# A change to a kernel

A Trainium2 kernel in raw Bass. Each change is traced through the code before it is run; then its result is given, and at the end why.

## The inputs

From the reference program:

~~~python
kernel_name = 'mk_decoder_preln_d2_seqx_r8_d6f03a'
~~~

The reference program's inputs, by name, type and shape:

~~~text
x: float32 [32, 56, 128]
ctx_1024: float32 [32, 1500, 128]
L0_attn_Wq: float32 [128, 128]
L0_attn_Wk: float32 [128, 128]
L0_attn_Wv: float32 [128, 128]
L0_attn_rel_table: float32 [255, 16]
L0_attn_gamma: float32 [128]
L0_attn_beta: float32 [128]
L0_xattn_Wq: float32 [128, 1024]
L0_xattn_bq: float32 [1024]
L0_xattn_Wk: float32 [128, 1024]
L0_xattn_bk: float32 [1024]
L0_xattn_Wv: float32 [128, 1024]
L0_xattn_bv: float32 [1024]
L0_xattn_Wo: float32 [1024, 128]
L0_xattn_bo: float32 [128]
L0_ffn_Wg: float32 [128, 8]
L0_ffn_W1: float32 [8, 128, 512]
L0_ffn_b1: float32 [8, 512]
L0_ffn_W2: float32 [8, 512, 128]
L0_ffn_b2: float32 [8, 128]
L1_attn_k1: float32 [16, 128]
L1_attn_k2: float32 [16, 128]
L1_attn_k3: float32 [16, 128]
L1_attn_a1: float32 [16, 64, 1]
L1_attn_a2: float32 [16, 64, 1]
L1_attn_b1: float32 [16, 64, 1]
L1_attn_b2: float32 [16, 64, 1]
L1_attn_c: float32 [16, 64, 1]
L1_attn_value_weight: float32 [16, 128, 64]
L1_attn_output_weight: float32 [16, 128, 64]
L1_xattn_Wq: float32 [128, 128]
L1_xattn_Wk: float32 [128, 128]
L1_xattn_Wv: float32 [128, 128]
L1_xattn_Wo: float32 [128, 128]
L1_ffn_shared_gate: float32 [256, 128]
L1_ffn_shared_up: float32 [256, 128]
L1_ffn_shared_down: float32 [128, 256]
L1_ffn_gate_w: float32 [8, 128, 256]
L1_ffn_up_w: float32 [8, 128, 256]
L1_ffn_down_w: float32 [8, 256, 128]
L1_ffn_router_w: float32 [8, 128]
L1_ffn_routing_bias: float32 [8]
~~~

## The kernel

This version passes the check below. Parts that the changes do not touch are left out, as marked.

~~~python
import numpy as np
import concourse.bass as bass
from contextlib import ExitStack
from concourse import mybir
ALU = mybir.AluOpType
ACT = mybir.ActivationFunctionType
F32 = mybir.dt.float32
BF16 = mybir.dt.bfloat16
F16 = mybir.dt.float16
AX = mybir.AxisListType.X
B, S, D, H = 32, 56, 128, 16
NT = 16
TP = NT * 128
SK = 1500
KT, NK = 125, 12
# ... lines 16 to 20 left out
    def wait_ge(self, sem, n):
        if self.had.get(id(sem), 0) < n:
            self.had[id(sem)] = n
            self.e.wait_ge(sem, n)
class Signal:
    def __init__(self, sem, base, step):
        self.sem, self.base, self.step = sem, base, step
# ... lines 28 to 35 left out
def decoder(nc, a, out):
    with ExitStack() as ctx:
# ... lines 38 to 40 left out
        def signal(name, total, step=1):
            if name not in sems:
                sems[name] = [ctx.enter_context(nc.semaphore(name)), 0]
            s = Signal(sems[name][0], sems[name][1], step)
            sems[name][1] += total * step
            return s
        ps = ctx.enter_context(nc.psum_tensor("ps", [128, 8, 512], F32))
        XR = sb("XR", [128, NT, D])
        ident = sb("ident", [128, 128])
        XT = [sb("XT0", [128, TP]), sb("XT1", [128, TP])]
        ARENA = sb("ARENA", [128, ARENA_WORDS])
# ... lines 52 to 57 left out
        def mem(n, dt=F32):
            w = n if dt == F32 else (n + 1) // 2
            place["used"] += w
            assert place["used"] <= ARENA_WORDS, place["used"]
            o = place["used"] - w if place["low"] else ARENA_WORDS - place["used"]
            v = ARENA[:, o:o + w]
            return v if dt == F32 else v.bitcast(dt)
# ... lines 65 to 75 left out
        def ln_power(e, w, k, t):
            w.wait_ge(*half_set(1))
            w.wait_ge(*ln_eps(16 * k + t + 1))
            e.tensor_tensor(rs[:, t:t + 1], rs[:, t:t + 1], mhalf[:, 0:1], ALU.pow).then_inc(ln_inv.sem, 1)
# ... lines 80 to 98 left out
        def final_dve(e, w, k, t):
            ln_stats(e, w, k, t)
            if t:
                ln_scale(e, w, k, t - 1)
            if t == NT - 1:
                ln_scale(e, w, k, t)
        def final_pe(e, w, k, t, free):
            if t:
                ln_turn(e, w, k, t - 1, 7, free)
            if t == NT - 1:
                ln_turn(e, w, k, t, 7, free)
        def final_act(e, w, k, t):
            if t:
                ln_copy(e, w, k, t - 1, 7)
            if t == NT - 1:
                ln_copy(e, w, k, t, 7)
        free = [None] * 8
# ... lines 116 to 136 left out
        def l0_attn():
            wq, wk, wv = mem(128), mem(128), mem(128)
            gam, bet, hm, pm = mem(128), mem(128), mem(16), mem(128)
# ... lines 140 to 157 left out
            q_mm, k_mm, q_cp, k_cp = (signal(n, 4) for n in ("q_mm", "k_mm", "q_cp", "k_cp"))
            doubled, v_mm, v_cp = signal("doubled", 8), signal("v_mm", 8), signal("v_cp", 8)
            heads_p, heads_d, scored = signal("heads_p", 16), signal("heads_d", 16), signal("scored", 16)
            maxed, shifted, exped = signal("maxed", 16), signal("shifted", 16), signal("exped", 16)
            summed, inverted, divided = signal("summed", 16), signal("inverted", 16), signal("divided", 16)
            turned, biased, applied = signal("turned", 32), signal("biased", 32), signal("applied", 16)
            post_sum, post_var, post_eps, post_inv = (signal("post_" + n, 16) for n in ("sum", "var", "eps", "inv"))
            post_y, post_g, post_b, added = (signal(n, 16) for n in ("post_y", "post_g", "post_b", "added"))
            ring, at = 0, {}
# ... lines 167 to 171 left out
            def load(e, w):
# ... lines 173 to 180 left out
                for ap, f, lo, hi in rel_parts:
                    src = bass.AP(rt.tensor, (6 - ap) * 16 + 56 * (lo - 16 * ap), [[56, hi - lo], [112, 8], [1, 56]])
# ... lines 183 to 185 left out
            def pe(e, w):
# ... lines 187 to 209 left out
                for n in range(4):
                    bq, bk = 2 + 2 * (n % 2), 3 + 2 * (n % 2)
                    sl = slice(512 * n, 512 * n + 512)
# ... lines 213 to 387 left out
        def l0_xattn():
            wq, wk, wv = mem(1024), mem(1024), mem(1024)
            wo = mem(1024).rearrange("p (c n) -> p c n", c=8)
# ... lines 391 to 401 left out
            V = mem(8 * 1024).rearrange("p (b n) -> p b n", b=8)
# ... lines 403 to 418 left out
            q_mm, k_mm, q_cp, k_cp = (signal(n, 32) for n in ("q_mm", "k_mm", "q_cp", "k_cp"))
            v_mm, v_cp, v_cpa = signal("v_mm", 64), signal("v_cp", 32), signal("v_cpa", 32)
            scored, maxed, shifted, exped = (signal(n, 16) for n in ("scored", "maxed", "shifted", "exped"))
            summed, inverted, divided = signal("summed", 16), signal("inverted", 16), signal("divided", 16)
            turned, p_dve, p_act = signal("turned", 32), signal("p_dve", 16), signal("p_act", 16)
            applied, c_cp = signal("applied", 32), signal("c_cp", 32)
            projected, joined, added = signal("projected", 16), signal("joined", 16), signal("added", 16)
# ... lines 426 to 434 left out
            ring, at = 0, {}
# ... lines 436 to 642 left out
            def pool(e, w):
                w.wait_ge(*xb_cp(1))
                def add(t):
# ... lines 646 to 793 left out
        def l0_ffn():
# ... lines 795 to 822 left out
            x_pe, x_dve, x_act, x_pool, _ = experts(
# ... lines 824 to 933 left out
        def l1_attn():
# ... lines 935 to 957 left out
            v_mm, z_step, z_exp, v_cp, u_mul = (signal(n, c) for n, c in (("v_mm", 16), ("z_step", 48), ("z_exp", 16),
# ... lines 959 to 961 left out
            turned, o_cp, projected, joined = signal("turned", 32), signal("o_cp", 32), signal("projected", 16), signal("joined", 16)
# ... lines 963 to 973 left out
            def chore_dve(e, w, i):
                r, part = divmod(i, 3)
# ... lines 976 to 998 left out
            def chore_act(e, w, i):
                r, part = divmod(i, 3)
# ... lines 1001 to 1046 left out
            def dve(e, w):
                w.wait_ge(*total(4))
                e.tensor_scalar(P2, P2, 20.0, -20.0, ALU.min, ALU.max).then_inc(p2_clip.sem, 1)
                for t in range(NT + 1):
                    if t < NT:
# ... lines 1052 to 1073 left out
                        e.reciprocal(di, di).then_inc(d_step.sem, 1)
# ... lines 1075 to 1082 left out
                    if t:
                        w.wait_ge(*projected(t))
                        e.tensor_tensor(XR[:, t - 1, :], ps[:, 7, 0:128], XR[:, t - 1, :], ALU.add).then_inc(joined.sem, 1)
                        w.wait_ge(*joined(t))
                        final_dve(e, w, 4, t - 1)
                        stages[4].parts["chore_dve"](e, w, t - 1)
            def act(e, w):
                w.wait_ge(*p2_clip(3))
                e.activation(P2, P2, ACT.Exp, bias=0.0, scale=1.0).then_inc(p2_exp.sem, 1)
                for t in range(NT + 1):
                    if t < NT:
# ... lines 1094 to 1098 left out
                        w.wait_ge(*v_mm(t + 1))
                        e.copy(Vs[:, t % 2, :].rearrange("p (b n) -> p b n", b=2), ps[:, 0:2, :]).then_inc(v_cp.sem, 1)
# ... lines 1101 to 1103 left out
                    if u:
                        w.wait_ge(*projected(u))
                    for hf in range(2):
                        w.wait_ge(*turned(2 * u + hf + 1))
                        e.copy(OT[:, 4 * hf:4 * hf + 4, :], ps[:, 5 + hf, :].rearrange("p (c n) -> p c n", c=4)).then_inc(o_cp.sem, 1)
                    final_act(e, w, 4, u)
            def pool(e, w):
                for t in range(NT + 1):
                    if t < NT:
                        i = t % 2
                        zi = z[:, i, :]
                        w.wait_ge(*v_cp(t + 1))
# ... lines 1116 to 1120 left out
                        w.wait_ge(*o2_mul(t + 1))
                        e.tensor_tensor(O[:, i, :], O[:, i, :], O2, ALU.add).then_inc(o_add.sem, 1)
                    if t:
                        ln_power(e, w, 4, t - 1)
# ... lines 1125 to 1138 stand in the diff
            Qt = mem(512)
            Qh, Ql = mem(TP, BF16), mem(TP, BF16)
            QS = mem(4 * TP, BF16).rearrange("p (g n) -> p g n", g=4)
# ... lines 1142 to 1239 stand in the diff
                for dst, src in loads:
                    e.dma_start(dst, src).then_inc(c1_in.sem, 16)
# ... lines 1242 to 1251 stand in the diff
                    w.wait_ge(*q_split(s % 2 + 1))
                    for g in range(4):
                        e.dma_start(QS[32 * s:32 * s + 32, g, :], src[32 * g:32 * g + 32, :]).then_inc(qs_in.sem, 16)
                for step in order():
                    if step[0] == "split" and step[2] == 2:
# ... lines 1257 to 1271 stand in the diff
                    sl = slice(512 * n, 512 * n + 512)
                    w.wait_ge(*ln_out(64 + 4 * n + 4))
                    w.wait_ge(*free[0])
                    w.wait_ge(*free[1])
                    e.matmul(ps[:, 0, :], wq, xT[:, sl], start=True, stop=True)
                    e.matmul(ps[:, 1, :], wqr, xT[:, sl], start=True, stop=True).then_inc(q_mm.sem, 1)
# ... lines 1278 to 1321 stand in the diff
                        for h in range(2):
                            u = (2 * n + h) % 3
                            if free[u]:
# ... lines 1325 to 1382 stand in the diff
                    sl = slice(512 * n, 512 * n + 512)
                    w.wait_ge(*q_mm(n + 1))
                    e.tensor_tensor(v8(Q[:, sl]), v8(ps[:, 0, :]), bc(cq), ALU.mult).then_inc(q_step.sem, 1)
                    if n:
# ... lines 1387 to 1389 left out
                    e.tensor_tensor(Q[:, sl], Q[:, sl], Qt, ALU.add).then_inc(q_step.sem, 1)
                w.wait_ge(*q_step(12))
                e.tensor_copy(Qh, Q[:, :]).then_inc(q_split.sem, 1)
                w.wait_ge(*q_split(1))
# ... lines 1394 to 1422 stand in the diff
                        w.wait_ge(*shift_step(5 * b + 2))
                        e.tensor_tensor(mxl[0:112, :], mx8[0:112, :], mxh[0:112, :], ALU.subtract).then_inc(shift_step.sem, 1)
                        if b:
                            w.wait_ge(*shift_t(b))
                        w.wait_ge(*blank(4))
                        for k, src in enumerate((mxh, mxl)):
                            w.wait_ge(*shift_step(5 * b + 2 + k))
                            e.tensor_tensor(MS[0:112, :, 96:128].rearrange("p (g a) (j x) -> p g a j x", g=4, j=4)[:, :, :, :, k],
                                            src[0:112, :].rearrange("p (g a) -> p g a", g=4).unsqueeze(3).broadcast_to([112, 4, 2, 4]),
                                            cm[0:112].unsqueeze(1).broadcast_to([112, 4, 2, 4]), ALU.mult).then_inc(shift_step.sem, 1)
                    elif kind == "full":
                        if b >= 2:
# ... lines 1435 to 1497 stand in the diff
                        for h in range(2):
# ... lines 1499 to 1517 stand in the diff
                        w.wait_ge(*k_hi(3 * b + ch + 1))
                        e.tensor_tensor(Kl[:, sl], T1[:, ch % 2, :], Kh[:, sl], ALU.subtract).then_inc(k_lo.sem, 1)
                    elif kind == "mask":
                        w.wait_ge(*c1_in(len(loads)))
                        w.wait_ge(*blank(4))
                        w.wait_ge(*qs_in(12))
                        if b >= 2:
# ... lines 1525 to 1538 stand in the diff
            wr, rb = mem(8), mem(8)
            wg = mem(9 * 256).rearrange("p (e f) -> p e f", e=9)
            wu = mem(9 * 256).rearrange("p (e f) -> p e f", e=9)
# ... lines 1542 to 1549 left out
            loads = [(wr, a[p + "router_wT"]),
                     (rb, a[p + "routing_bias"].rearrange("(o n) -> o n", o=1).broadcast_to([128, 8])),
# ... lines 1552 to 1560 left out
            x_pe, x_dve, x_act, _, x_end = experts(
                xT, 9, 2, lambda x, c: wu[:, x, 128 * c:128 * c + 128], lambda x, c: wd[:, x, c, :], hT, W,
                None, lambda x, c: wg[:, x, 128 * c:128 * c + 128], sg, lambda x: x < 8, None, hidden_zero)
            def load(e, w):
                for dst, src in loads:
                    e.dma_start(dst, src).then_inc(f1_in.sem, 16)
# ... lines 1567 to 1575 left out
            def dve(e, w):
                w.wait_ge(*f1_in(len(loads)))
                w.wait_ge(*routed(1))
                e.tensor_tensor(L, ps[:, 0, 0:128].rearrange("p (t e) -> p t e", t=NT),
                                rb.unsqueeze(1).broadcast_to([128, NT, 8]), ALU.add).then_inc(logits.sem, 1)
                w.wait_ge(*logit_exp(1))
                e.tensor_scalar(L, L, 1.0, None, ALU.add).then_inc(logits.sem, 1)
                w.wait_ge(*logits(2))
                e.reciprocal(L, L).then_inc(logits.sem, 1)
                w.wait_ge(*logits(3))
                top2(e, w, L, (M1, M2), t1, t8, L2, rev, best, 0)
                e.tensor_tensor(t8, M1, M2, ALU.add).then_inc(weigh.sem, 1)
# ... lines 1588 to 1619 left out
        def on_sync(e):
# ... lines 1621 to 1627 left out
            for h in range(2):
                e.dma_start(ov[h], XR[64 * h:64 * h + S, :, :]).then_inc(stored.sem, 16)
# ... lines 1630 to 1653 left out
def constants():
    c = {}
    c["c_ident"] = np.eye(128, dtype=np.float32)
    p = np.arange(128)
    own = (p[:, None] % 32) // 8 == np.arange(4)[None, :]
    c["c_head"] = ((p[:, None] // 8 == np.arange(16)[None, :]) * 128.0 ** -0.5).astype(np.float32)
    c["c_par2"] = ((p[:, None] >= 56) == np.arange(2)[None, :]).astype(np.float32)
    c["c_parity"] = ((p[:, None] >= 56) == (p[None, :] // 8 % 2)).astype(np.float32)
# ... lines 1662 to 1671 stand in the diff
    c["c_causal"] = np.tile(np.where(np.arange(56)[None, :] <= q[:, None], 0.0, -1e10), (1, 8)).astype(np.float32)
    same = (p[:, None] // 64 == p[None, :] // 64) & valid[:, None] & valid[None, :]
    c["c_tri"] = (same & (p[:, None] <= p[None, :])).astype(np.float32)
    c["c_tristrict"] = (valid[:, None] & (p[:, None] < p[None, :])).astype(np.float32)
    c["c_rev"] = np.tile(8.0 - np.arange(8), (128, 1)).astype(np.float32)
    c["c_n"] = np.where(valid, np.linspace(0.0, 1.0, 56, dtype=np.float32)[np.minimum(q, 55)], 0)[:, None].astype(np.float32)
    inv = (1.0 / np.float32(10000.0) ** (np.arange(0, 8, 2, dtype=np.float32) / 8)).astype(np.float32)
    fr = np.outer(np.arange(SK, dtype=np.float32), inv).astype(np.float32)
    emb = np.concatenate([fr, fr], -1)
    cos, sin = np.cos(emb).T, np.sin(emb).T
    sgn = np.where(np.arange(8) < 4, -1.0, 1.0)[:, None]
    c["c_cos"] = np.tile(cos, (16, 1)).astype(np.float32)
# ... lines 1684 to 1733 left out
~~~

## The check

Each version is built for the chip and then run in the instruction-level simulator with its race detector on. The run must end, and the outputs must be finite and agree with the reference within bounds. A version can fail by a data race, a semaphore race, a deadlock, NaN or inf, wrong values, a read of memory that it has not written, or a refusal by the build. The simulator fills memory that was never written with NaN and refuses most reads of bytes that still belong to an earlier tile.

## Change 1, to the kernel above

~~~diff
--- before.py
+++ after.py
@@ -1125,14 +1125,13 @@
             return Stage(load=load, chore_dve=chore_dve, chore_act=chore_act, pe=pe, dve=dve, act=act, pool=pool,
                          end=lambda: [ln_t(80), ln_x(80), ln_out(80), ln_inv(80)])
         def l1_xattn():
-            wq, wqr, wk, wkr, wv = (mem(128) for _ in range(5))
-            wo = mem(256).rearrange("p (h n) -> p h n", h=2)
-            hm, cm, fm = mem(4), mem(8).rearrange("p (a j) -> p a j", a=2), mem(64)
+            wq, wqr, wk, wkr, wv, wo = (mem(128) for _ in range(6))
+            hm, cm = mem(4), mem(8).rearrange("p (a j) -> p a j", a=2)
             cos, sin = mem(SK), mem(SK)
             cq, sq = mem(64), mem(64)
             C = mem(3 * SK).rearrange("p (i k) -> p i k", i=3)
-            KS = mem(3 * 4 * SK, BF16).rearrange("p (i g k) -> p i g k", i=3, g=4)
-            V = mem(2 * NK * 512, BF16).rearrange("p (i t g s n) -> p i t g s n", i=2, t=NK, g=4, s=4)
+            KS = mem(4 * 4 * SK, BF16).rearrange("p (i g k) -> p i g k", i=4, g=4)
+            V = mem(3 * NK * 136).rearrange("p (i t g n) -> p i t g n", i=3, t=NK, g=8)
             T1, T2 = mem(2 * 500).rearrange("p (i k) -> p i k", i=2), mem(2 * 500).rearrange("p (i k) -> p i k", i=2)
             Kh, Kl = mem(SK, BF16), mem(SK, BF16)
             Q = XT[1]
@@ -1142,98 +1141,97 @@
             Q0 = mem(2 * 896, BF16).rearrange("p (i g j s) -> p i g j s", i=2, g=4, j=4)
             Q1 = mem(2 * 896, BF16).rearrange("p (i n) -> p i n", i=2)
             NP_ = 4
-            Pb = mem(NP_ * 896)
-            Ph = Pb.bitcast(BF16).rearrange("p (i n x) -> p i n x", i=NP_, x=2)[:, :, :, 1]
-            Pb = Pb.rearrange("p (i n) -> p i n", i=NP_)
-            Pl = mem(NP_ * 896, F16).rearrange("p (i n) -> p i n", i=NP_)
+            Pb = mem(NP_ * 896).rearrange("p (i n) -> p i n", i=NP_)
             mxp = mem(8 * 3).rearrange("p (e c) -> p e c", e=8)
             mx8, mxl = mem(8), mem(8)
             mxh = mem(8, BF16)
             MS = mem(8 * 128).rearrange("p (e n) -> p e n", e=8)
-            Om = mem(896).rearrange("p (h n) -> p h n", h=2)
-            Or = mem(224).rearrange("p (g s) -> p g s", g=4)
-            R = mem(8)
-            Y = mem(64)
-            YT = mem(4 * 128).rearrange("p (i h n) -> p i h n", i=2, h=2)
-            hm2 = mem(8)
+            Om = mem(224)
+            R = mem(16).rearrange("p (u j c) -> p u j c", u=2, j=2)
+            Y = mem(128)
+            YT = mem(2 * 128).rearrange("p (i n) -> p i n", i=2)
             xT = XT[0]
             p = "L1_xattn_"
-            LAG = 3
-            woT = a[p + "WoT"].rearrange("(u h r) n -> u r h n", u=2, h=2)
+            LAG = 2
             loads = [(wq, a[p + "WqT"]), (wqr, a[p + "WqRT"]), (wk, a[p + "WkT"]), (wkr, a[p + "WkRT"]),
-                     (wv, a[p + "WvT"]), (wo[0:32], woT[0]), (wo[32:64], woT[1]),
-                     (hm, a["c_hmask1"]), (cm, a["c_pair"]), (fm, a["c_fold"]), (cos, a["c_cos"]),
+                     (wv, a[p + "WvT"]), (wo, a[p + "WoT"]),
+                     (hm, a["c_hmask1"]), (cm, a["c_pair"]), (cos, a["c_cos"]),
                      (sin, a["c_sin"]), (cq, a["c_cosq"]), (sq, a["c_sinq"])]
-            third = lambda i: (B + 2 - i) // 3
             c1_in, qs_in = signal("c1_in", len(loads), 16), signal("qs_in", 12, 16)
-            ctx_in = [signal("ctx_in%d" % i, third(i), 16) for i in range(3)]
-            ks_in = [signal("ks_in%d" % i, 12 * third(i), 16) for i in range(3)]
+            ctx_in = [signal("ctx_in%d" % i, (B + 2 - i) // 3, 16) for i in range(3)]
+            ks_in = [signal("ks_in%d" % i, 12 * (B // 4), 16) for i in range(4)]
             ctx_of = lambda b: ctx_in[b % 3](b // 3 + 1)
-            ks_of = lambda b: ks_in[b % 3](12 * (b // 3) + 12)
+            ks_of = lambda b: ks_in[b % 4](12 * (b // 4) + 12)
             blank = signal("blank", 4)
             q_mm, q_step, q_split = signal("q_mm", 4), signal("q_step", 12), signal("q_split", 2)
             k_mm = signal("k_mm", 6 * B)
             k_cos, k_sin, k_sum, k_hi, k_lo = (signal("k_" + n, 3 * B) for n in ("cos", "sin", "sum", "hi", "lo"))
             masked = signal("masked", B)
-            v_mm, v_hi, v_lo = (signal("v_" + n, 6 * B) for n in ("mm", "hi", "lo"))
-            peak_mm, peaked = signal("peak_mm", 24 * B), signal("peaked", 24 * B)
+            v_mm, v_cp = signal("v_mm", 3 * B), signal("v_cp", 3 * B)
+            peak_mm, peaked = signal("peak_mm", 12 * B), signal("peaked", 12 * B)
             shift_step, shift_t, q_full = signal("shift_step", 5 * B), signal("shift_t", B), signal("q_full", B)
             scored, exped = signal("scored", 2 * NK * B), signal("exped", 2 * NK * B)
-            low_d, low_p = signal("low_d", NK * B // 3), signal("low_p", 2 * NK * B // 3)
-            applied, owned, folded = signal("applied", NK * B), signal("owned", B), signal("folded", B)
+            applied, owned = signal("applied", NK * B), signal("owned", B)
             o_mm, o_rc, o_div, o_t, o_cp = (signal("o_" + n, B) for n in ("mm", "rc", "div", "t", "cp"))
             projected, joined = signal("projected", NT), signal("joined", NT)
             def side(b):
                 f = [[] for _ in range(NK)]
+                first = b == 0
+                if first:
+                    for k in range(12):
+                        f[k // 2].append(("peak", 1, k))
+                if b + 2 < B:
+                    for k in range(12):
+                        f[6 + k // 2 if first else k].append(("peak", b + 2, k))
                 if b + 1 < B:
-                    f[0].append(("mask", b + 1))
-                    for k in range(24):
-                        f[1 + k // 3].append(("peak", b + 1, k // 3, k % 3))
-                    f[9].append(("shift", b + 1))
-                    f[10].append(("full", b + 1))
+                    f[6 if first else 0].append(("shift", b + 1))
+                    f[7 if first else 2].append(("full", b + 1))
+                if b + 3 < B:
+                    f[8 if first else 4].append(("mask", b + 3))
+                    for ch in range(3):
+                        f[1 + 2 * ch].append(("keys", b + 3, ch))
+                        f[2 + 2 * ch].append(("split", b + 3, ch))
                 if b + 2 < B:
-                    for ch in range(3):
-                        f[2 * ch] += [("keys", b + 2, ch, 0), ("keys", b + 2, ch, 1)]
-                        f[2 * ch + 1].append(("split", b + 2, ch))
-                if b + 1 < B:
-                    for q in range(6):
-                        u = (0, 2, 4, 6, 8, 9)[q]
-                        f[u].insert(1, ("values_lo", b + 1, q))
-                        f[u].insert(0, ("values", b + 1, q))
+                    for q in range(3):
+                        f[7 + 2 * q - q // 2].append(("values", b + 2, q))
                 if b >= 1:
-                    f[4].append(("close", b - 1))
+                    f[3].append(("fold", b - 1))
+                    f[5].append(("turn", b - 1))
+                    if b % 2 == 0:
+                        f[7].append(("out", b // 2 - 1))
+                        f[9].append(("norm", b // 2 - 1))
                 return f
             def order():
-                for b in range(2):
+                for b in range(3):
                     for ch in range(3):
-                        yield from (("keys", b, ch, 0), ("keys", b, ch, 1), ("split", b, ch))
+                        yield from (("keys", b, ch), ("split", b, ch))
                     if b == 0:
                         yield ("mask", 0)
-                        for q in range(6):
-                            yield from (("values", 0, q), ("values_lo", 0, q))
-                for k in range(24):
-                    yield ("peak", 0, k // 3, k % 3)
-                yield from (("shift", 0), ("full", 0))
+                        yield ("mask", 1)
+                    if b < 2:
+                        for q in range(3):
+                            yield ("values", b, q)
+                    if b == 1:
+                        for k in range(12):
+                            yield ("peak", 0, k)
+                        yield ("shift", 0)
+                yield from (("full", 0), ("mask", 2))
                 for n in range(B * NK + LAG):
                     b, kt = divmod(n, NK)
-                    extra = []
                     if n < B * NK:
                         yield ("score", b, kt)
-                        extra = side(b)[kt]
-                    if 1 <= n <= B * NK:
-                        yield ("low", n - 1)
-                    main = [("apply", *divmod(n - LAG, NK), g) for g in range(4)] if n >= LAG else []
-                    for k in range(max(len(main), len(extra))):
-                        yield from extra[k:k + 1]
-                        yield from main[k:k + 1]
-                yield ("close", B - 1)
+                    if n >= LAG:
+                        yield ("apply", *divmod(n - LAG, NK))
+                        if kt == LAG - 1:
+                            yield ("own", b - 1)
+                    if n < B * NK:
+                        yield from side(b)[kt]
+                yield from (("fold", B - 1), ("turn", B - 1), ("out", NT - 1), ("norm", NT - 1))
             at, turn = {}, 0
             for step in order():
-                uses = {"keys": [step], "values": [step], "peak": [step],
-                        "close": [("fold", step[1]), ("turn", step[1])] + ([("out", step[1])] if step[1] % 2 else [])}
-                for key in uses.get(step[0], []):
-                    turn += 1
-                    at[key] = 5 + turn % 3
+                if step[0] in ("keys", "values", "peak", "full", "fold", "turn", "out"):
+                    at[step] = 4 + 2 * turn
+                    turn = 1 - turn
             def fetch(e, w, b):
                 e.dma_start(C[:, b % 3, :], a["ctxT"][b]).then_inc(ctx_in[b % 3].sem, 16)
             def load(e, w):
@@ -1242,10 +1240,10 @@
                 for b in range(3):
                     fetch(e, w, b)
             def chore_dve(e, w, i):
-                if i < 8:
-                    e.memset(V[:, i // 4, 3 * (i % 4):3 * (i % 4) + 3], 1.0)
+                if i < 6:
+                    e.memset(V[:, i // 2, 6 * (i % 2):6 * (i % 2) + 6], 1.0)
                 elif i < 14:
-                    j, g = divmod(i - 8, 2)
+                    j, g = divmod(i - 6, 2)
                     e.memset(KS[96:128, j, 2 * g:2 * g + 2, :], 1.0)
             def sp(e, w):
                 for s, src in enumerate((Qh, Ql, Qh)):
@@ -1257,15 +1255,17 @@
                         b = step[1]
                         w.wait_ge(*k_hi(3 * b + 3))
                         w.wait_ge(*k_lo(3 * b + 3))
-                        if b >= 3:
-                            w.wait_ge(*scored(2 * NK * (b - 2)))
+                        if b >= 4:
+                            w.wait_ge(*scored(2 * NK * (b - 3)))
                         for s, src in enumerate((Kh, Kh, Kl)):
                             for g in range(4):
-                                e.dma_start(KS[32 * s:32 * s + 32, b % 3, g, :], src[32 * g:32 * g + 32, :]) \
-                                    .then_inc(ks_in[b % 3].sem, 16)
-                    elif step[0] == "values_lo" and step[2] == 5 and step[1] + 3 < B:
-                        w.wait_ge(*v_mm(6 * step[1] + 6))
-                        fetch(e, w, step[1] + 3)
+                                e.dma_start(KS[32 * s:32 * s + 32, b % 4, g, :], src[32 * g:32 * g + 32, :]) \
+                                    .then_inc(ks_in[b % 4].sem, 16)
+                    elif step[0] == "values" and step[2] == 2 and step[1] + 3 < B:
+                        b = step[1]
+                        w.wait_ge(*k_mm(6 * b + 6))
+                        w.wait_ge(*v_mm(3 * b + 3))
+                        fetch(e, w, b + 3)
             def pe(e, w):
                 w.wait_ge(*c1_in(len(loads)))
                 for n in range(4):
@@ -1278,44 +1278,45 @@
                     free[0] = free[1] = q_step(3 * n + 2)
                 for step in order():
                     kind, b = step[:2]
+                    b1 = at.get(step)
                     if kind == "keys":
-                        _, b, ch, part = step
-                        b1 = at[step]
+                        ch = step[2]
+                        w.wait_ge(*ctx_of(b))
+                        for part, wt in enumerate((wk, wkr)):
+                            w.wait_ge(*free[b1 + part])
+                            e.matmul(ps[:, b1 + part, 0:500], wt, C[:, b % 3, 500 * ch:500 * ch + 500],
+                                     start=True, stop=True).then_inc(k_mm.sem, 1)
+                        free[b1], free[b1 + 1] = k_cos(3 * b + ch + 1), k_sin(3 * b + ch + 1)
+                    elif kind == "values":
+                        q = step[2]
                         w.wait_ge(*ctx_of(b))
                         w.wait_ge(*free[b1])
-                        e.matmul(ps[:, b1, 0:500], wkr if part else wk, C[:, b % 3, 500 * ch:500 * ch + 500],
-                                 start=True, stop=True).then_inc(k_mm.sem, 1)
-                        free[b1] = (k_sin if part else k_cos)(3 * b + ch + 1)
-                    elif kind == "values":
-                        _, b, q = step
-                        b1 = at[step]
-                        w.wait_ge(*ctx_of(b))
-                        w.wait_ge(*free[b1])
-                        for k in range(2):
-                            kt = 2 * q + k
+                        for k in range(4):
+                            kt = 4 * q + k
                             m = e.matmul(ps[0:KT, b1, 128 * k:128 * k + 128], C[:, b % 3, KT * kt:KT * kt + KT], wv,
                                          start=True, stop=True)
                         m.then_inc(v_mm.sem, 1)
-                        free[b1] = v_lo(6 * b + q + 1)
+                        free[b1] = v_cp(3 * b + q + 1)
                     elif kind == "peak":
-                        _, b, x, ch = step
-                        b1 = at[step]
+                        g, ch = divmod(step[2], 3)
                         w.wait_ge(*ks_of(b))
                         w.wait_ge(*masked(b + 1))
-                        w.wait_ge(*free[b1])
-                        e.matmul(ps[0:112, b1, 0:500], Q0[:, b % 2, x // 2, 2 * (x % 2):2 * (x % 2) + 2, :],
-                                 KS[:, b % 3, x // 2, 500 * ch:500 * ch + 500], start=True, stop=True).then_inc(peak_mm.sem, 1)
-                        free[b1] = peaked(24 * b + 3 * x + ch + 1)
+                        for h in range(2):
+                            w.wait_ge(*free[b1 + h])
+                            m = e.matmul(ps[0:112, b1 + h, 0:500], Q0[:, b % 2, g, 2 * h:2 * h + 2, :],
+                                         KS[:, b % 4, g, 500 * ch:500 * ch + 500], start=True, stop=True)
+                        m.then_inc(peak_mm.sem, 1)
+                        free[b1] = free[b1 + 1] = peaked(12 * b + step[2] + 1)
                     elif kind == "full":
                         w.wait_ge(*shift_step(5 * b + 5))
                         for x in range(8):
-                            b1 = 6 + x // 4
-                            w.wait_ge(*free[b1])
-                            m = e.transpose(ps[:, b1, 112 * (x % 4):112 * (x % 4) + 112], MS[0:112, x, :], ident[0:112, 0:112])
+                            w.wait_ge(*free[b1 + x // 4])
+                            m = e.transpose(ps[:, b1 + x // 4, 112 * (x % 4):112 * (x % 4) + 112], MS[0:112, x, :],
+                                            ident[0:112, 0:112])
                         m.then_inc(shift_t.sem, 1)
-                        free[6] = free[7] = q_full(b + 1)
+                        free[b1] = free[b1 + 1] = q_full(b + 1)
                     elif kind == "score":
-                        _, b, kt = step
+                        kt = step[2]
                         n = NK * b + kt
                         w.wait_ge(*ks_of(b))
                         w.wait_ge(*q_full(b + 1))
@@ -1325,58 +1326,51 @@
                                 w.wait_ge(*free[u])
                             for g in (2 * h, 2 * h + 1):
                                 m = e.matmul(ps[0:KT, u, 224 * (g % 2):224 * (g % 2) + 224],
-                                             KS[:, b % 3, g, KT * kt:KT * kt + KT], Q1[:, b % 2, 224 * g:224 * g + 224],
+                                             KS[:, b % 4, g, KT * kt:KT * kt + KT], Q1[:, b % 2, 224 * g:224 * g + 224],
                                              start=True, stop=True)
                             m.then_inc(scored.sem, 1)
                             free[u] = exped(2 * n + h + 1)
                     elif kind == "apply":
-                        _, b, kt, g = step
+                        kt = step[2]
                         n = NK * b + kt
-                        w.wait_ge(*v_lo(6 * b + 6))
-                        w.wait_ge(*low_done(n))
-                        if kt == 0:
-                            w.wait_ge(*free[3 + g // 2])
-                        for part in (Ph, Pl):
-                            m = e.matmul(ps[:, 3 + g // 2, 224 * (g % 2):224 * (g % 2) + 224],
-                                         V[0:KT, b % 2, kt, g].rearrange("p s n -> p (s n)"),
-                                         part[0:KT, n % NP_, 224 * g:224 * g + 224],
-                                         start=(kt == 0 and g % 2 == 0 and part is Ph),
-                                         stop=(kt == NK - 1 and g % 2 == 1 and part is Pl), skip_group_check=True)
-                        if g == 3:
-                            m.then_inc(applied.sem, 1)
-                            if kt == NK - 1:
-                                free[3] = free[4] = owned(b + 1)
-                    elif kind == "close":
-                        b1 = at["fold", b]
-                        w.wait_ge(*folded(b + 1))
+                        w.wait_ge(*blank(4))
+                        w.wait_ge(*v_cp(3 * b + kt // 4 + 1))
+                        w.wait_ge(*exped(2 * n + 2))
+                        if kt == 0 and b:
+                            w.wait_ge(*owned(b))
+                        for x in range(8):
+                            c, u = x % 4, x // 4
+                            m = e.matmul(ps[32 * c:32 * c + 17, 3, 112 * u:112 * u + 112], V[0:KT, b % 3, kt, x, :],
+                                         Pb[0:KT, n % NP_, 112 * x:112 * x + 112], start=(kt == 0 and u == 0),
+                                         stop=(kt == NK - 1 and u == 1), skip_group_check=True)
+                        m.then_inc(applied.sem, 1)
+                        free[3] = owned(b + 1)
+                    elif kind == "fold":
+                        w.wait_ge(*owned(b + 1))
                         w.wait_ge(*free[b1])
-                        for u in range(2):
-                            m = e.matmul(ps[0:112, b1, 64 * u:64 * u + 64],
-                                         Or[:, 2 * u:2 * u + 2, :].rearrange("p g s -> p (g s)"), fm, start=True, stop=True)
+                        for i in range(4):
+                            m = e.transpose(ps[0:56, b1, 128 * i:128 * i + 128], Om[:, 56 * i:56 * i + 56], ident[:, :])
                         m.then_inc(o_mm.sem, 1)
                         free[b1] = o_div(b + 1)
-                        b1 = at["turn", b]
+                    elif kind == "turn":
                         w.wait_ge(*free[b1])
                         w.wait_ge(*o_div(b + 1))
-                        e.transpose(ps[0:64, b1, 0:112], Y[0:112, :], ident[0:112, 0:112]).then_inc(o_t.sem, 1)
+                        e.transpose(ps[:, b1, 0:56], Y[0:56, :], ident[0:56, 0:56]).then_inc(o_t.sem, 1)
                         free[b1] = o_cp(b + 1)
-                        if b % 2:
-                            t = b // 2
-                            b1 = at["out", b]
-                            w.wait_ge(*free[b1])
-                            w.wait_ge(*o_cp(b + 1))
-                            for h in range(2):
-                                m = e.matmul(ps[:, b1, 0:128], YT[0:64, t % 2, h, :], wo[0:64, h, :], start=(h == 0), stop=(h == 1))
-                            m.then_inc(projected.sem, 1)
-                            free[b1] = joined(t + 1)
-                            final_pe(e, w, 5, t, free)
-            low_done = lambda n: low_d(n // 3 + 1) if n % 3 == 0 else low_p(n - n // 3)
+                    elif kind == "out":
+                        t = step[1]
+                        w.wait_ge(*free[b1])
+                        w.wait_ge(*o_cp(2 * t + 2))
+                        e.matmul(ps[:, b1, 0:128], YT[:, t % 2, :], wo, start=True, stop=True).then_inc(projected.sem, 1)
+                        free[b1] = joined(t + 1)
+                    elif kind == "norm":
+                        final_pe(e, w, 5, step[1], free)
             def dve(e, w):
                 w.wait_ge(*c1_in(len(loads)))
-                e.tensor_copy(hm2.rearrange("p (a j) -> p a j", a=2), hm.unsqueeze(1).broadcast_to([128, 2, 4])).then_inc(blank.sem, 1)
                 e.memset(QS[96:128], 0.0).then_inc(blank.sem, 1)
                 e.memset(MS, 0.0).then_inc(blank.sem, 1)
-                e.memset(YT[0:64], 0.0).then_inc(blank.sem, 1)
+                e.memset(YT, 0.0).then_inc(blank.sem, 1)
+                e.memset(ps[:, 3, 0:224], 0.0).then_inc(blank.sem, 1)
                 bc = lambda v: v.unsqueeze(1).broadcast_to([128, 8, 64])
                 v8 = lambda v: v.rearrange("p (b s) -> p b s", b=8)
                 for n in range(4):
@@ -1394,29 +1388,25 @@
                 e.tensor_tensor(Ql, Q[:, :], Qh, ALU.subtract).then_inc(q_split.sem, 1)
                 for step in order():
                     kind, b = step[:2]
+                    b1 = at.get(step)
                     if kind == "keys":
-                        _, b, ch, part = step
+                        ch = step[2]
                         x, sl = ch % 2, slice(500 * ch, 500 * ch + 500)
-                        before = 3 * b + ch - (1, 2, 2)[ch] if ch < 2 else 3 * b
-                        if (b or ch == 2):
-                            w.wait_ge(*k_lo(before + 1))
-                        w.wait_ge(*k_mm(6 * b + 2 * ch + part + 1))
-                        if part:
-                            e.tensor_tensor(T2[:, x, :], ps[:, at[step], 0:500], sin[:, sl], ALU.mult).then_inc(k_sin.sem, 1)
-                        else:
-                            e.tensor_tensor(T1[:, x, :], ps[:, at[step], 0:500], cos[:, sl], ALU.mult).then_inc(k_cos.sem, 1)
-                    elif kind == "values_lo":
-                        _, b, q = step
-                        pv = ps[0:KT, at["values", b, q], 0:256].rearrange("p (k g n) -> p k g n", k=2, g=4)
-                        hi, lo = (V[0:KT, b % 2, 2 * q:2 * q + 2, :, s, :] for s in range(2))
-                        w.wait_ge(*v_hi(6 * b + q + 1))
-                        e.tensor_tensor(lo, pv, hi, ALU.subtract).then_inc(v_lo.sem, 1)
+                        if b or ch == 2:
+                            w.wait_ge(*k_lo(3 * b + (-1, 0, 1)[ch]))
+                        w.wait_ge(*k_mm(6 * b + 2 * ch + 1))
+                        e.tensor_tensor(T1[:, x, :], ps[:, b1, 0:500], cos[:, sl], ALU.mult).then_inc(k_cos.sem, 1)
+                        w.wait_ge(*k_mm(6 * b + 2 * ch + 2))
+                        e.tensor_tensor(T2[:, x, :], ps[:, b1 + 1, 0:500], sin[:, sl], ALU.mult).then_inc(k_sin.sem, 1)
                     elif kind == "peak":
-                        _, b, x, ch = step
-                        w.wait_ge(*peak_mm(24 * b + 3 * x + ch + 1))
-                        e.tensor_reduce(mxp[0:112, x, ch:ch + 1], ps[0:112, at[step], 0:500], AX, ALU.max).then_inc(peaked.sem, 1)
+                        g, ch = divmod(step[2], 3)
+                        if b:
+                            w.wait_ge(*shift_step(5 * (b - 1) + 1))
+                        w.wait_ge(*peak_mm(12 * b + step[2] + 1))
+                        e.tensor_reduce(mxp[0:112, 2 * g:2 * g + 2, ch], ps[0:112, b1:b1 + 2, 0:500], AX, ALU.max) \
+                            .then_inc(peaked.sem, 1)
                     elif kind == "shift":
-                        w.wait_ge(*peaked(24 * b + 24))
+                        w.wait_ge(*peaked(12 * b + 12))
                         e.tensor_reduce(mx8[0:112, :], mxp[0:112], AX, ALU.max, negate=True).then_inc(shift_step.sem, 1)
                         w.wait_ge(*shift_step(5 * b + 1))
                         e.tensor_copy(mxh[0:112, :], mx8[0:112, :]).then_inc(shift_step.sem, 1)
@@ -1435,63 +1425,48 @@
                             w.wait_ge(*scored(2 * NK * (b - 1)))
                         w.wait_ge(*masked(b + 1))
                         w.wait_ge(*shift_t(b + 1))
-                        e.tensor_tensor(Q1[:, b % 2, :].rearrange("p (h n) -> p h n", h=2), ps[:, 6:8, 0:448],
+                        e.tensor_tensor(Q1[:, b % 2, :].rearrange("p (h n) -> p h n", h=2), ps[:, b1:b1 + 2, 0:448],
                                         Q0[:, b % 2].rearrange("p (h g) j s -> p h (g j s)", h=2), ALU.add).then_inc(q_full.sem, 1)
-                    elif kind == "low" and step[1] % 3 == 0:
-                        n = step[1]
-                        if n >= NP_:
-                            w.wait_ge(*applied(n - NP_ + 1))
-                        w.wait_ge(*exped(2 * n + 2))
-                        e.tensor_tensor(Pl[0:KT, n % NP_, :], Pb[0:KT, n % NP_, :], Ph[0:KT, n % NP_, :], ALU.subtract).then_inc(low_d.sem, 1)
-                    elif kind == "apply" and step[2:] == (NK - 1, 3):
-                        w.wait_ge(*applied(NK * b + NK))
-                        e.tensor_tensor(Om.rearrange("p h (k s) -> p h k s", k=8),
-                                        ps[:, 3:5, 0:448].rearrange("p h (k s) -> p h k s", k=8),
-                                        hm2.unsqueeze(1).unsqueeze(3).broadcast_to([128, 2, 8, 56]), ALU.mult).then_inc(owned.sem, 1)
-                        if b:
-                            w.wait_ge(*o_mm(b))
-                        w.wait_ge(*owned(b + 1))
-                        e.tensor_reduce(Or, Om.rearrange("p h (g j s) -> p (h g) s j", g=2, j=4), AX, ALU.add).then_inc(folded.sem, 1)
-                    elif kind == "close":
-                        v = ps[0:112, at["fold", b], 0:128].rearrange("p (u x k d) -> p u x k d", u=2, x=2, k=4)
-                        w.wait_ge(*o_mm(b + 1))
-                        e.reciprocal(R[0:112, :].rearrange("p (u k) -> p u k", u=2), v[:, :, 1, :, 0]).then_inc(o_rc.sem, 1)
+                    elif kind == "fold":
+                        v = ps[0:56, b1, :].rearrange("p (u j c r) -> p u j c r", u=2, j=2, c=4)
+                        yv = Y[0:56, :].rearrange("p (u c j d) -> p u c j d", u=2, c=4, j=2)
                         if b:
                             w.wait_ge(*o_t(b))
+                        w.wait_ge(*o_mm(b + 1))
+                        e.reciprocal(R[0:56], v[:, :, :, :, 16]).then_inc(o_rc.sem, 1)
                         w.wait_ge(*o_rc(b + 1))
-                        for u in range(2):
-                            m = e.tensor_tensor(Y[0:112, 32 * u:32 * u + 32].rearrange("p (k d) -> p k d", k=4), v[:, u, 0],
-                                                R[0:112, 4 * u:4 * u + 4].unsqueeze(2).broadcast_to([112, 4, 8]), ALU.mult)
+                        for j in range(2):
+                            m = e.tensor_tensor(yv[:, :, :, j, :], v[:, :, j, :, 8 * j:8 * j + 8],
+                                                R[0:56, :, j, :].unsqueeze(3).broadcast_to([56, 2, 4, 8]), ALU.mult)
                         m.then_inc(o_div.sem, 1)
-                        t = b // 2
-                        if t >= 2:
-                            w.wait_ge(*projected(t - 1))
-                        w.wait_ge(*o_t(b + 1))
-                        e.tensor_copy(YT[0:64, t % 2, :, 64 * (b % 2):64 * (b % 2) + 56],
-                                      ps[0:64, at["turn", b], 0:112].rearrange("p (h s) -> p h s", h=2)).then_inc(o_cp.sem, 1)
-                        if b % 2:
-                            w.wait_ge(*projected(t + 1))
-                            e.tensor_tensor(XR[:, t, :], ps[:, at["out", b], 0:128], XR[:, t, :], ALU.add).then_inc(joined.sem, 1)
-                            w.wait_ge(*joined(t + 1))
-                            final_dve(e, w, 5, t)
+                    elif kind == "out":
+                        t = step[1]
+                        w.wait_ge(*projected(t + 1))
+                        e.tensor_tensor(XR[:, t, :], ps[:, b1, 0:128], XR[:, t, :], ALU.add).then_inc(joined.sem, 1)
+                    elif kind == "norm":
+                        t = step[1]
+                        w.wait_ge(*joined(t + 1))
+                        final_dve(e, w, 5, t)
             def act(e, w):
+                w.wait_ge(*blank(4))
                 for step in order():
                     kind, b = step[:2]
+                    b1 = at.get(step)
                     if kind == "split":
-                        _, b, ch = step
+                        ch = step[2]
                         if b:
                             w.wait_ge(*ks_of(b - 1))
                         w.wait_ge(*k_sum(3 * b + ch + 1))
                         e.copy(Kh[:, 500 * ch:500 * ch + 500], T1[:, ch % 2, :]).then_inc(k_hi.sem, 1)
                     elif kind == "values":
-                        _, b, q = step
-                        if b >= 2:
-                            w.wait_ge(*applied(NK * (b - 2) + 2 * q + 2))
-                        w.wait_ge(*v_mm(6 * b + q + 1))
-                        e.copy(V[0:KT, b % 2, 2 * q:2 * q + 2, :, 0, :],
-                               ps[0:KT, at[step], 0:256].rearrange("p (k g n) -> p k g n", k=2, g=4)).then_inc(v_hi.sem, 1)
+                        q = step[2]
+                        if b >= 3:
+                            w.wait_ge(*applied(NK * (b - 3) + 4 * q + 4))
+                        w.wait_ge(*v_mm(3 * b + q + 1))
+                        e.copy(V[0:KT, b % 3, 4 * q:4 * q + 4, :, 0:16],
+                               ps[0:KT, b1, :].rearrange("p (k g n) -> p k g n", k=4, g=8)).then_inc(v_cp.sem, 1)
                     elif kind == "score":
-                        _, b, kt = step
+                        kt = step[2]
                         n = NK * b + kt
                         if n >= NP_:
                             w.wait_ge(*applied(n - NP_ + 1))
@@ -1499,19 +1474,30 @@
                             w.wait_ge(*scored(2 * n + h + 1))
                             e.activation(Pb[0:KT, n % NP_, 448 * h:448 * h + 448], ps[0:KT, (2 * n + h) % 3, 0:448], ACT.Exp,
                                          bias=0.0, scale=1.0).then_inc(exped.sem, 1)
-                    elif kind == "close" and b % 2:
+                    elif kind == "own":
+                        if b:
+                            w.wait_ge(*o_mm(b))
+                        w.wait_ge(*applied(NK * b + NK))
+                        e.copy(Om, ps[:, 3, 0:224]).then_inc(owned.sem, 1)
+                    elif kind == "turn":
+                        t = b // 2
+                        if t >= 2:
+                            w.wait_ge(*projected(t - 1))
+                        w.wait_ge(*o_t(b + 1))
+                        e.copy(YT[:, t % 2, 64 * (b % 2):64 * (b % 2) + 56], ps[:, b1, 0:56]).then_inc(o_cp.sem, 1)
+                    elif kind == "norm":
                         w.wait_ge(*q_split(2))
-                        final_act(e, w, 5, b // 2)
+                        final_act(e, w, 5, step[1])
             def pool(e, w):
                 for step in order():
                     kind, b = step[:2]
-                    if kind == "keys" and step[3]:
-                        _, b, ch, _ = step
+                    if kind == "keys":
+                        ch = step[2]
                         w.wait_ge(*k_cos(3 * b + ch + 1))
                         w.wait_ge(*k_sin(3 * b + ch + 1))
                         e.tensor_tensor(T1[:, ch % 2, :], T1[:, ch % 2, :], T2[:, ch % 2, :], ALU.add).then_inc(k_sum.sem, 1)
                     elif kind == "split":
-                        _, b, ch = step
+                        ch = step[2]
                         sl = slice(500 * ch, 500 * ch + 500)
                         if b:
                             w.wait_ge(*ks_of(b - 1))
@@ -1525,14 +1511,8 @@
                             w.wait_ge(*q_full(b - 1))
                         e.tensor_tensor(Q0[:, b % 2], QS[:, :, 64 * b:64 * b + 56].unsqueeze(2).broadcast_to([128, 4, 4, 56]),
                                         hm.unsqueeze(1).unsqueeze(3).broadcast_to([128, 4, 4, 56]), ALU.mult).then_inc(masked.sem, 1)
-                    elif kind == "low" and step[1] % 3:
-                        n = step[1]
-                        if n >= NP_:
-                            w.wait_ge(*applied(n - NP_ + 1))
-                        w.wait_ge(*exped(2 * n + 2))
-                        e.tensor_tensor(Pl[0:KT, n % NP_, :], Pb[0:KT, n % NP_, :], Ph[0:KT, n % NP_, :], ALU.subtract).then_inc(low_p.sem, 1)
-                    elif kind == "close" and b % 2:
-                        ln_power(e, w, 5, b // 2)
+                    elif kind == "norm":
+                        ln_power(e, w, 5, step[1])
             return Stage(load=load, chore_dve=chore_dve, sp=sp, pe=pe, dve=dve, act=act, pool=pool,
                          end=lambda: [ln_t(96), ln_x(96), ln_out(96), ln_inv(96), joined(NT)])
         def l1_ffn():
@@ -1662,10 +1642,6 @@
     c["c_hmask1"] = own.astype(np.float32)
     f = (p >= 56).astype(int)
     c["c_pair"] = np.stack([(2 * jp + f)[:, None] == np.arange(4) for jp in range(2)], 1).astype(np.float32)
-    fold = np.zeros((128, 64), np.float32)
-    r = np.arange(32)
-    fold[r, r] = fold[32 + r, r] = fold[64 + r, 32 + r] = 1.0
-    c["c_fold"] = fold
     q = p % 64
     valid = q < 56
     c["c_valid"] = valid.astype(np.float32)[:, None]
~~~

### Trace

**Step 1. The hunks in order.**
- Allocation: `wo` becomes 128 words, `fm`, `Pl`, `Or` and `hm2` go, KS gets 4 slots, V becomes fp32 `[3, 12, 8, 17]`, and Om, R, Y and YT are resized.
- Signals: `ks_in` becomes four signals, `v_cp` replaces `v_hi`/`v_lo`, and `low_d`, `low_p` and `folded` go. `peaked` counts 12 per batch.
- `side` and `order`: new placement of peak, shift, full, mask, keys, values, fold, turn, out and norm. `LAG` is 2.
- `at`: banks 4/5 or 6/7 alternate.
- Chores: ones are written into V (6 pieces) and KS (8 pieces).
- `sp`: KS slot is `b % 4`; fetch moves to `values` q = 2.
- `pe`: paired banks; apply goes to bank 3 in four 32-partition strips; fold uses transposes.
- `dve`: `blank` now has a memset of bank 3; peak reduces two banks and gains a wait; fold is new.
- `act`: V copy, Om copy (`own`), YT copy.
- `pool`: the low-part work is removed.
- Constants: `c_fold` is removed.

**Step 2. Space.** In words: weights −128, `fm` −64, KS 9000 to 12000 (+3000), V 6144 to 4896 (−1248), Pl −1792, Om −672, Or −224, R +8, Y +64, YT −256, hm2 −8. The sum is −1320, so the stage shrinks. The assert in `mem` is not at risk from this stage.

**Step 3. Chores.** For i = 0..5, `V[:, i // 2, 6 * (i % 2):...]` covers slots 0..2 and both halves of 12. For i = 6..13, `divmod(i - 6, 2)` gives j = 0..3, so all four KS slots are set. The stage before, `l1_attn`, calls the chore for i = 0..15. PE apply waits `blank(4)`, which DVE increments after those memsets, and ACT also waits `blank(4)` before it writes V. Closed.

**Step 4. Apply and bank 3.** Output `ps[32 * c:32 * c + 17, 3, 112 * u:...]` starts at 0/32/64/96, the column tile positions that the Trainium skill's tensor engine page allows. For kt = 0, u = 0 each c starts with `start=True`, clearing its own quadrant of bank 3. For u = 1 the bits are clear on columns 112..223, so those matmuls overwrite and later ones accumulate. This matches the Trainium skill's PSUM rule of bits per quadrant and column. Rows 17..31 of each quadrant keep the memset zeros, so the Om copy reads written data. Reuse is held by `w.wait_ge(*owned(b))`. Whether `l1_attn`'s readers of bank 3 all precede the DVE memset rests partly on lines left out.

**Step 5. Fold layout.** `Om[:, 56 * i:...]` with i = 2u + j lands at column 128i + 32c + r, which the view `(u j c r)` reads. Head is 2x + j with x = 4u + c; Y's `(u c j d)` gives 16x + 8j + d, natural row order for `wo`. R is written in `u j c` order and read with d broadcast. Free dimensions never exceed three. The layout is consistent.

**Step 6. Own, turn, out.** `own` is yielded at kt = 1 once n ≥ 2, so own(b−1) follows apply(b−1, 11); for b = 0 at n = 1 nothing is yielded. The last, own(31), comes at n = 385. ACT's wait `o_mm(b)` concerns fold(b−1), which is earlier in the order. The YT wait `projected(t - 1)` matches its two slots. These close.

**Step 7. mxp has a single copy: can peaks of one batch run before the previous batch's shift has read it?** The guard is new in DVE's peak branch:
`if b: w.wait_ge(*shift_step(5 * (b - 1) + 1))`.
So peak(2, k) needs `shift_step` at 6. Increments of `shift_step` stand only in DVE's `shift` branch: the negated reduce, the `mxh` copy, the `mxl` subtract and two MS products, five per batch. Count 6 is therefore the first instruction of shift(1).

Prologue: `order()` yields peak(0, 0..11), then shift(0). For b = 0 there is no wait. `shift_step` reaches 5.

First trip, b = 0, `first` true. `f[k // 2]` receives peak(1, k), filling f[0]..f[5]. These wait `shift_step(1)`, already met by shift(0). Closed for batch 1.

In the same loops, `f[6 + k // 2 if first else k].append(("peak", b + 2, k))` puts peak(2, 0) and peak(2, 1) in f[6]. Only afterwards does `f[6 if first else 0].append(("shift", b + 1))` append shift(1) to f[6]. The list begins peak(2, 0), peak(2, 1), shift(1).

`order()` yields `from side(b)[kt]` in list order, so at b = 0, kt = 6 DVE meets peak(2, 0) first. It emits a wait for `shift_step` ≥ 6 while the count is 5.

**Step 8. Could the wait be skipped or met elsewhere?** The wrapper drops a wait only when `self.had.get(id(sem), 0)` is already at least n. DVE's earlier waits on this semaphore reach 3 (`5 * b + 2 + k` with b = 0, k = 1), so the wait is emitted. No PE, ACT, Pool or SP line printed increments `shift_step`. DVE runs its queue strictly in order, so shift(1) sits behind the wait that it alone can satisfy. This is a self-deadlock.

A middle trip shows the same: for b = 5, f[0] holds peak(7, 0), then shift(6), and peak(7, 0) waits for `shift_step(31)`, the first step of shift(6).

**Step 9. What the other engines do.** PE issues the matmuls of peak(2, 0) and continues. Its full(1) waits `shift_step(10)`, which never comes, and any later use of the bank pair of peak(2, 0) waits on `peaked`. ACT and Pool stop behind PE and DVE. Nothing breaks the cycle.

**Step 10. Remaining places, briefly.** KS reuse waits `scored(2 * NK * (b - 3))`, the end of batch b−4, correct for four slots. The V copy waits `applied(NK * (b - 3) + 4 * q + 4)`, correct for three slots. Fetch waits both `k_mm` and `v_mm` of the old C slot. PE waits `free` on each bank of a pair before it writes. None of these shows an earlier failure.

**Step 11. Weighing.** The arithmetic, the space and the new operands hold up. The order inside f[6] of batch 0 makes DVE wait for its own later instruction on every schedule, during the first batch's scores. An ordering gap around bank 3 at stage entry is only possible, and its lines are partly unseen. The forecast is a hang of the vector queue at peak(2, 0), reported as a deadlock.

Verdict before the run: it deadlocks (chance of passing: 3 in 100).

### Result

The version failed with a data race.

~~~text
RaceCondition: Single-core race (core 0)
WRITE(ARENA) without proper synchronization with prior op READ(ARENA) which is Pool instruction #266, but this WRITE is only synchronized with Pool instructions through #265.
Prior Instruction I-22057 :  PL TensorTensor wait:S[k_hi]>=3 out=[dt.bfloat16@ARENA_set+57108:[[89800, 128], [1, 500]]] in=[dt.float32@ARENA_set+25304:[[44900, 128], [1, 500]], dt.bfloat16@ARENA_set+55608:[[89800, 128], [1, 500]]] op=AluOpType.subtract  update:S[k_lo]++1
Current Instruction I-15174 : DVE TensorTensor wait:S[k_mm]>=43 out=[dt.float32@ARENA_set+25304:[[44900, 128], [1, 500]]] in=[dt.float32@ps_set+2048:[[4096, 128], [1, 500]], dt.float32@ARENA_set+780:[[44900, 128], [1, 500]]] op=AluOpType.mult  update:S[k_cos]++1
~~~

## Trying a fix

DVE writes `T1` (float32, offset 25304) while Pool may still read it. Pool's `k_hi` 3 is batch 0, chunk 2. The two earlier `k_mm` signals total 4 + 32, so DVE's `k_mm` 43 is 36 + 7: batch 1, chunk 0. Both chunks use slot 0. The new tuple `(-1, 0, 1)` makes DVE wait for `k_lo` 2, chunk 1's subtract; the old code waited for 3. Chunk 0 needs 3b, chunk 1 needs 3b - 1, chunk 2 needs 3b + 1, hence `(0, -1, 1)`, which also covers `T2`.

The prologue race preceded the deadlock of steps 7 and 8. That fault is real too: `peak(b + 2, 0)` stands before the `shift(b + 1)` it waits for. The wait protects `mxp`, so the repair moves `shift` to the front of its list.

~~~diff
--- before.py
+++ after.py
@@ -1185,5 +1185,5 @@
                         f[6 + k // 2 if first else k].append(("peak", b + 2, k))
                 if b + 1 < B:
-                    f[6 if first else 0].append(("shift", b + 1))
+                    f[6 if first else 0].insert(0, ("shift", b + 1))
                     f[7 if first else 2].append(("full", b + 1))
                 if b + 3 < B:
@@ -1394,5 +1394,5 @@
                         x, sl = ch % 2, slice(500 * ch, 500 * ch + 500)
                         if b or ch == 2:
-                            w.wait_ge(*k_lo(3 * b + (-1, 0, 1)[ch]))
+                            w.wait_ge(*k_lo(3 * b + (0, -1, 1)[ch]))
                         w.wait_ge(*k_mm(6 * b + 2 * ch + 1))
                         e.tensor_tensor(T1[:, x, :], ps[:, b1, 0:500], cos[:, sl], ALU.mult).then_inc(k_cos.sem, 1)
~~~

DVE now waits for the last Pool read of each `T1` slot, and that `split` precedes the waiting `keys` step in `order()`. `shift(b + 1)` follows all twelve of its peaks and precedes the peaks that overwrite `mxp`. No count or space total changes. The remaining risk is a fault never reached so far: the strip matmuls' accumulation in bank 3. A pass is likely. Chance of passing: 83 in 100.

The patched version passed the check.

The run confirms that both hunks together pass in the simulator; the patched version was not run on a chip. The tuple cures the race at the waiting line. `insert(0, ...)` removes the ordering cycle by the code, but no run reached that hang or tested either hunk alone. With `ch % 2` kept, chunk 0 cannot be written while the previous batch's chunk 2 is still in use. Of the change, only chunk 0's looser wait is taken back: it waits for 3b again, as before the change.

## Why change 1 failed

A slot may be rewritten only after its last reader. Engines synchronize only through semaphores, as the Trainium skill's page "Trainium Architecture — The Big Picture" says. The removed `before + 1` supplied at least the needed counts. By the code, a chip could compute wrong values too: DVE may overwrite `T1` while Pool still reads it for the subtract.

A second rule: in one in-order queue, a wait must stand behind every increment that it needs from that same queue. Before the change, `side` queued only the next batch's peaks, with `shift` after them.

The trace in hindsight. No step visited the DVE `keys` branch. Step 1's `dve` line omits its changed wait, and step 10, headed "Remaining places", leaves `T1` out. What step 10 says of the places it lists holds, but the list is not complete. Listing the halves for chunks 0, 1, 2 and then the next 0 gives 0, 1, 0, 0, and the last reuse is the one to check.

The numbers of steps 2 to 6 recount correctly. The deadlock in steps 7 and 8 follows from the code. The race comes first, in the prologue of `order()`, so step 11's forecast that the run would report a deadlock was wrong.

To carry over. When a change rewrites the wait guarding a double buffer, list slot and required count for consecutive uses across the batch boundary: with three chunks over two halves, `ch % 2` repeats a half there.
